# A change to a kernel

A Trainium2 kernel in raw Bass for eight cores. Each change is traced through the code before it is run; then its result is given, and at the end why.

## The inputs

From the reference program:

~~~python
kernel_name = 'mk_seq_postln_d1_jaxref_1024_66a343'
def setup_inputs(seed: int = 0):
    np.random.seed(seed)
    _w = jnp.asarray
    def _L0_attn_setup():
        import jax, jax.numpy as jnp
        import numpy as np
        B, N, D, H, BS = (4, 4096, 1024, 16, 64)
        key = jax.random.key(seed)
        ks = jax.random.split(key, 5)
        s = 0.02
        w = lambda k: jax.random.normal(k, (D, D), dtype=jnp.float32) * s
        return {'x': jax.random.normal(ks[0], (B, N, D), dtype=jnp.float32), 'Wq': w(ks[1]), 'bq': jnp.zeros((D,), jnp.float32), 'Wk': w(ks[2]), 'bk': jnp.zeros((D,), jnp.float32), 'Wv': w(ks[3]), 'bv': jnp.zeros((D,), jnp.float32), 'Wo': w(ks[4]), 'bo': jnp.zeros((D,), jnp.float32), 'global_indices': jnp.array([0, N // BS - 1], dtype=jnp.int32)}
    _L0_attn_in = _L0_attn_setup()
    def _L0_ffn_setup():
        import jax, jax.numpy as jnp
        import numpy as np
        B, S, D, H, E, K = (4, 2048, 1024, 4096, 4, 2)
        key = jax.random.key(seed)
        ks = jax.random.split(key, 7)
        s1 = 1.0 / np.sqrt(D)
        s2 = 1.0 / np.sqrt(H)
        return {'x': jax.random.normal(ks[0], (B, S, D), jnp.float32), 'w1': jax.random.uniform(ks[1], (E, D, H), jnp.float32, -s1, s1), 'b1': jax.random.uniform(ks[2], (E, H), jnp.float32, -s1, s1), 'w2': jax.random.uniform(ks[3], (E, H, D), jnp.float32, -s2, s2), 'b2': jax.random.uniform(ks[4], (E, D), jnp.float32, -s2, s2), 'wr': jax.random.uniform(ks[5], (D, E), jnp.float32, -s1, s1), 'br': jax.random.uniform(ks[6], (E,), jnp.float32, -s1, s1)}
    _L0_ffn_in = _L0_ffn_setup()
    _d = {
        "L0_attn_x": _L0_attn_in["x"],
        "L0_attn_Wq": _L0_attn_in["Wq"],
        "L0_attn_bq": _L0_attn_in["bq"],
        "L0_attn_Wk": _L0_attn_in["Wk"],
        "L0_attn_bk": _L0_attn_in["bk"],
        "L0_attn_Wv": _L0_attn_in["Wv"],
        "L0_attn_bv": _L0_attn_in["bv"],
        "L0_attn_Wo": _L0_attn_in["Wo"],
        "L0_attn_bo": _L0_attn_in["bo"],
        "L0_attn_global_indices": _L0_attn_in["global_indices"],
        "L0_ffn_w1": _L0_ffn_in["w1"],
        "L0_ffn_b1": _L0_ffn_in["b1"],
        "L0_ffn_w2": _L0_ffn_in["w2"],
        "L0_ffn_b2": _L0_ffn_in["b2"],
        "L0_ffn_wr": _L0_ffn_in["wr"],
        "L0_ffn_br": _L0_ffn_in["br"],
    }
    _x0 = _d["L0_attn_x"]
    _d["L0_attn_x"] = jax.random.normal(jax.random.fold_in(jax.random.key(seed), 1), (16, 2048, 1024), dtype=_x0.dtype)
    del _x0
    return _d
~~~

## The kernel

This version passes the check below. Parts that the changes do not touch are left out, as marked.

~~~python
from contextlib import ExitStack
import numpy as np
import concourse.bass as bass
import concourse.mybir as mybir
from concourse.bass_utils import run_bass_kernel_spmd
F32 = mybir.dt.float32
BF16 = mybir.dt.bfloat16
U32 = mybir.dt.uint32
AF = mybir.ActivationFunctionType
ALU = mybir.AluOpType
AX = mybir.AxisListType
N_CORES = 8
B_CORE = 2
SEQ = 2048
D = 1024
NH = 16
DH = 64
BS = 64
NB = SEQ // BS
E = 4
HID = 4096
TOK = B_CORE * SEQ
NPR = 8
NCH = SEQ // 128
NBLK = TOK // 128
TILE = 512
NFULL, NHALF = 14, 7
ORDER = ("F",) * NFULL + ("H",) * NHALF
NT = len(ORDER)
NQ = [4 if o == "F" else 2 for o in ORDER]
QC = [sum(NQ[:j]) for j in range(NT + 1)]
CS_HC = (1, 3, 4, 6, 7)
CAP = TOK
VT = 40
GROUPS = ((0, 8), (8, 8), (16, 8), (24, 6), (30, 2))
XLD = [(kind, NCH * b + c) for b in range(B_CORE) for kind in "wo" for c in range(NCH)]
XIDX = {key: i for i, key in enumerate(XLD)}
TRASH = 512
SEMS = (
    "const", "vi", "mqk", "cst_ld", "bo_ld", "bvb_ld", "wv_ld", "wo_ld", "wqk_ld0", "wqk_ld1",
    "xt_ld0", "xt_ld1", "xt_ld2", "xt_ld3", "bq8", "init_st", "wrb_ld", "rp_ld", "won_ld", "sm3", "wo_ps", "wow", "xws", "lg_ps", "lg_rd",
    "pp_ps0", "pp_ps1", "pp_ev0", "pp_ev1", "vg_cp", "g_cp", "gq_cp",
    "s_ps", "mx", "exp", "t_ps", "pt_ev", "pv_ps", "rz", "nrm", "ctx",
    "rmx", "rrz",
    "ct_ps", "ct_ev", "o_ps", "r_add", "bst", "agg", "lnv", "rstd", "nmr", "x1",
    "xr_ld0", "xr_ld1", "xr_ld2", "bo_s", "bo3", "cvt", "acc_st0", "acc_st1", "acc_st2", "xs_st0", "xs_st1",
    "rt", "rt_m", "rt_d", "rt_e", "rk_ps", "rt_i", "mc", "vt_st", "cn_ps", "idx", "cz",
    "cast0", "castr",
    "w1_ld0", "w1_ld1", "w1_ld2", "w1_ld3", "w1_ld4", "w1_ld5", "w1_ld6", "w1_ld7",
# ... lines 50 to 55 left out
def build_program(g_gather, g_keep):
    NK = len(g_keep)
    nc = bass.Bass("TRN2", target_bir_lowering=False)
    def hbm(name, shape, dt, kind="Internal"):
        return nc.dram_tensor(name, shape, dt, kind=kind).ap()
    IN = "ExternalInput"
# ... lines 62 to 87 left out
    S = {n: es.enter_context(nc.semaphore(n)) for n in SEMS}
    def sb(es_, name, shape, dtype):
        return es_.enter_context(nc.sbuf_tensor(name, shape, dtype))
    def psum(name, shape, dtype):
        return es.enter_context(nc.psum_tensor(name, shape, dtype))
# ... lines 93 to 120 left out
    wnew = sb(es, "wnew", [128, NT], U32)
    dum = sb(es, "dum", [1, 1], F32)
    tab = sb(es, "tab", [128, 2 * QC[NT]], U32)
    es_a = ExitStack()
# ... lines 125 to 128 left out
    V = sb(es_a, "V", [128, NCH * NH * 65], BF16)
    qT = [sb(es_a, f"qT{i}", [128, SEQ], BF16) for i in range(2)]
    wo = sb(es_a, "wo_sb", [128, 8 * D], BF16)
    ctx = sb(es_a, "ctx", [128, NCH * D], BF16)
    kTg = [sb(es_a, f"kTg{i}", [128, 128], BF16) for i in range(2)]
    qTg = [sb(es_a, f"qTg{i}", [128, 128], BF16) for i in range(2)]
# ... lines 135 to 150 left out
    with ExitStack() as e1:
        P = [sb(e1, f"P{i}", [128, 768], BF16) for i in range(3)]
        PT = [sb(e1, f"PT{i}", [128, 768], BF16) for i in range(2)]
        P_row = sb(e1, "P_row", [128, SEQ], BF16)
        PT_row = sb(e1, "PT_row", [128, SEQ], BF16)
        ntmp = [sb(e1, f"ntmp{i}", [128, 256], F32) for i in range(2)]
    es_a.close()
    wr_b = wv.bitcast(F32)
    won = ctx[:, 8 * D:16 * D]
    wrp = ctx.bitcast(F32)[:, 3584:3584 + 32]
    bop = ctx.bitcast(F32)[:, 3616:3624]
    sm = ctx.bitcast(F32)[:, 3624:3664]
    smr = ctx.bitcast(F32)[:, 3664:3704]
    sm3 = ctx[:, 7424:7544]
    wof = ctx.bitcast(F32)[:, 3800:3832]
    wor = ctx.bitcast(F32)[:, 3840:3872]
    vinit = junk.bitcast(U32)[:, 0:VT * 8]
    zrow = xb16[0]
    bo_b, bo_r = ctx.bitcast(F32)[:, 0:D], ctx.bitcast(F32)[:, D:2 * D]
    bo_p = [ctx[:, 4 * D:5 * D], ctx[:, 5 * D:6 * D], ctx[:, 6 * D:7 * D]]
    junkF = junk.bitcast(F32)
    es_f = ExitStack()
# ... lines 173 to 196 left out
    NPAIRS = NPR * B_CORE
    RANKS_AT = {}
    for g, (k0, nb) in enumerate(GROUPS):
        RANKS_AT.setdefault(min(k0 + nb, k0 - k0 % NCH + NCH - 1), []).append(g)
    def n_acc(i):
        return sum(1 for j in range(i % 3, i + 1, 3) if XLD[j][0] == "o")
    def next_rows(j, hf, q):
        n2 = NQ[j + 1] if j + 1 < NT else 0
        at = NQ[j] * hf + q
        return [q2 for q2 in range(n2) if max(0, 2 * NQ[j] - 1 - n2 + q2) == at]
    R1_STEP = {3: 0, 4: 1, 5: 2, 6: 3}
    R2_STEP = {7: 0, 8: 1, 9: 2, 10: 3}
    RT_STEP = {12: 0, 13: 1}
    RV_STEP = 15
    POS = {}
    nbank = [0, 0]
    def put(key, bank):
        POS[key] = (bank, nbank[bank])
        nbank[bank] += 1
    def kq_in_pair(n):
        return (n + 1) % NPR != 0
    def kq_part(n, c):
        m, s = (n + 1, c - 2) if c >= 2 else (n, c + 14)
        if m % NPR == 0 or m >= NPAIRS:
            return None
        return m, (s // 2) % 4, s // 8, s % 2
    def put_kq(n):
        for tt in range(4):
            put(("k", n, tt), 0)
            put(("q", n, tt), 1)
    def put_v(b):
        for c in range(NCH):
            put(("v", b, c, 0), 0)
            put(("v", b, c, 1), 1)
    put_kq(0)
    put_v(0)
    for n in range(NPAIRS):
        for c in range(NCH):
# ... lines 235 to 240 left out
            if NK and c in R2_STEP:
                put(("r2", n, 0, R2_STEP[c]), 1 if R2_STEP[c] < 3 else 0)
            if NK and c in RT_STEP:
                put(("rt", n, 0, RT_STEP[c]), 0)
# ... lines 245 to 257 left out
    def kq_col(t, which, dc):
        return wqk[t % 2][:, 1024 * which + 128 * dc:1024 * which + 128 * dc + 128]
    def vcol(c, h):
        return V[:, (NH * c + h) * 65:(NH * c + h) * 65 + 65]
    glob = set(g_keep)
    def plain_parts(c):
        keep = [g for g in (2 * c, 2 * c + 1) if g not in glob]
        if len(keep) == 2:
            return 0, 128
        if len(keep) == 0:
            return None
        return (0, 64) if keep[0] % 2 == 0 else (64, 128)
    def run_sync(sp):
        sp.dma_start(bqk[:, :], bqk_h).then_inc(S["cst_ld"], 16)
# ... lines 272 to 285 left out
        def load_x(i):
            if i >= 3:
                kind, k = XLD[i - 3]
                if kind == "w":
                    sp.wait_ge(S["xws"], E * (k + 1))
                else:
                    sp.wait_ge(S[f"acc_st{i % 3}"], 32 * n_acc(i - 3))
            k = XLD[i][1]
            sp.dma_start(xr[i % 3][:, :], x_h[128 * k:128 * k + 128, :]).then_inc(S[f"xr_ld{i % 3}"], 16)
# ... lines 295 to 313 left out
                    load_x(i + 3)
        sp.wait_ge(S["o_ps"], 2 * NBLK)
        sp.wait_ge(S["ct_ev"], NBLK)
        for i in range(3):
            sp.wait_ge(S[f"acc_st{i}"], 32 * n_acc(len(XLD) - 3 + (i - len(XLD)) % 3))
        for i in range(2):
            sp.wait_ge(S[f"xs_st{i}"], 16 * 16)
        sp.dma_start(b1a[:, :].rearrange("p (e k) -> p e k", k=32),
                     b1_h.rearrange("(e p) k -> p e k", p=128)).then_inc(S["b1a_ld"], 16)
        for i in range(32):
            e, k = i // 8, i % 8
            if i:
                sp.wait_ge(S["csm"], 8 * i)
            if i == 0:
                sp.wait_ge(S["cast0"], 16 * 16)
            if i == 8:
                sp.wait_ge(S["castr"], 48 * 16)
            sp.dma_start(w2c[:, :], w2s[k][128 * e:128 * e + 128, :]).then_inc(S["w2c_ld"], 16)
        sp.wait_ge(S["ft_ps"], QC[NT])
        sp.dma_start(b2sb, b2_h).then_inc(S["b2_ld"], 16)
        for i in range(4):
            sp.wait_ge(S[f"sc{i}"], 16 * len(range(i, 2 * QC[NT], 4)))
        sp.wait_ge(S["y_ps"], 2 * QC[NT])
        for g in range(8):
            for j in range(4):
                k = 4 * g + j
                for i in range(2):
                    sp.dma_start(tb[k][:, 512 * i:512 * i + 512],
                                 acc[i][128 * k:128 * k + 128, :]).then_inc(S[f"tl{g}"], 16)
        for k in range(NBLK):
            sp.wait_ge(S["t_y"], k + 1)
            sp.dma_start(y_h[128 * k:128 * k + 128, :], tb[k][:, :]).then_inc(S["y_st"], 16)
        sp.wait_ge(S["y_st"], 16 * NBLK)
    def run_gpsimd(gp):
        def load_wqk(n):
            if n >= 2:
                for w in range(2):
                    bank, m = POS[("kq"[w], n - 2, 3)]
                    gp.wait_ge(S[f"pp_ps{bank}"], m + 1)
            gp.dma_start(wqk[n % 2][:, :], wqk_h[n % NPR]).then_inc(S[f"wqk_ld{n % 2}"], 16)
        def load_xT(b):
            for t in range(4):
                gp.dma_start(xT[:, 4096 * t:4096 * t + 4096], xT_h[b][t]).then_inc(S[f"xt_ld{t}"], 16)
        load_wqk(0)
        load_xT(0)
        gp.dma_start(wv[:, :], wv_h).then_inc(S["wv_ld"], 16)
        gp.dma_start(bv_b[:, :], bv_h.partition_broadcast(128)).then_inc(S["bvb_ld"], 16)
        gp.memset(ones_bf[:, :], 1.0)
        gp.memset(ones32[:, :], 1.0)
        gp.memset(ident[:, :], 0.0)
        gp.memset(mq[:, :], 1.0)
        gp.memset(mk[:, :], -1e30)
        gp.memset(epsc[:, :], 1e-5)
        gp.memset(mcar[:, :], 0.0)
        gp.memset(mcar_bf[:, :], 0.0)
        for e in range(E):
            gp.memset(wts4[:, e:e + 1], float(E - e))
            gp.memset(ebase[:, e:e + 1], float(CAP * e))
        gp.memset(V[:, :].rearrange("p (c k) -> p c k", k=65)[:, :, 64:65], 1.0)
        gp.iota(k512[:, :], [[512, 8]], base=256, channel_multiplier=0, allow_small_or_imprecise_dtypes=True)
        gp.iota(iotu[:, 0:NFULL], [[2, NFULL]], base=0, channel_multiplier=0, allow_small_or_imprecise_dtypes=True)
        gp.iota(iotu[:, NFULL:NT], [[1, NHALF]], base=2 * NFULL, channel_multiplier=0,
                allow_small_or_imprecise_dtypes=True)
        for i, (d, de) in enumerate(((16, 1), (16, 1), (16, 1), (-48, -3), (16, 1), (16, 1), (16, 1), (16, 0))):
            gp.memset(bse[:, i:i + 1], float(d))
            gp.memset(bse[:, 8 + i:9 + i], float(de))
        gp.iota(iotp[:, :], [[0, 1]], base=0, channel_multiplier=1, allow_small_or_imprecise_dtypes=True)
        gp.iota(dd[:, :].rearrange("p (b k w) -> p b k w", k=2, w=2)[:, :, :, 0], [[128, NBLK], [0, 2]],
                base=0, channel_multiplier=1)
        gp.memset(zrow[:, :], 0.0)
        gp.memset(bo3[:, :], 0.0)
        gp.memset(vinit, 0).then_inc(S["vi"], 1)
        gp.wait_ge(S["vi"], 1)
        gp.iota(vinit.rearrange("p (t q w) -> p t q w", q=4, w=2)[:, :, :, 0], [[0, VT], [128, 4]],
                base=TOK, channel_multiplier=1).then_inc(S["vi"], 1)
        gp.affine_select(out=ident[:, :], in_=ident[:, :], compare_op=ALU.not_equal, fill=1.0,
                         base=0, pattern=[[-1, 128]], channel_multiplier=1)
        gp.affine_select(out=mq[:, :], in_=mq[:, :], compare_op=ALU.is_gt, fill=0.0,
                         base=1, pattern=[[1, 128]], channel_multiplier=-64).then_inc(S["mqk"], 1)
        gp.affine_select(out=mk[:, :], in_=mk[:, :], compare_op=ALU.is_gt, fill=0.0,
                         base=-191, pattern=[[1, 256]], channel_multiplier=192).then_inc(S["mqk"], 1)
        gp.wait_ge(S["mqk"], 2)
        gp.affine_select(out=mq[:, :], in_=mq[:, :], compare_op=ALU.is_gt, fill=0.0,
                         base=64, pattern=[[-1, 128]], channel_multiplier=64)
        gp.affine_select(out=mk[:, :], in_=mk[:, :], compare_op=ALU.is_gt, fill=0.0,
                         base=256, pattern=[[-1, 256]], channel_multiplier=-192)
        gp.affine_select(out=ltri[:, :], in_=ones_bf[:, :], compare_op=ALU.is_gt, fill=0.0,
                         base=0, pattern=[[1, 128]], channel_multiplier=-1).then_inc(S["const"], 1)
        jobs = [(w, s, k, e) for e in range(E) for k in range(8)
                for w, s in ((w1_h, w1s), (w2_h, w2s))]
        def cast(i):
            src, dst, k, e = jobs[i]
            gp.dma_start(dst[k][128 * e:128 * e + 128, :],
                         src[k][128 * e:128 * e + 128, :]).then_inc(S["cast0" if e == 0 else "castr"], 16)
        load_wqk(1)
        gp.dma_start(won, won_h).then_inc(S["won_ld"], 16)
        gp.dma_start(wo[:, :], wo_h).then_inc(S["wo_ld"], 16)
        for b in range(B_CORE):
            for pr in range(NPR):
                n = NPR * b + pr
                gp.wait_ge(S["s_ps"], 16 * n + 1)
                if n + 2 < NPAIRS:
                    load_wqk(n + 2)
                if pr == NPR - 1 and b + 1 < B_CORE:
                    bank, m = POS[("q", n, 3)]
                    gp.wait_ge(S[f"pp_ps{bank}"], m + 1)
                    load_xT(b + 1)
                    gp.wait_ge(S["xws"], E * NCH * (b + 1))
                    gp.dma_start(wv[:, :], wv_h).then_inc(S["wv_ld"], 16)
                for i in range(4):
                    cast(4 * n + i)
            for g, (k0, nb) in enumerate(GROUPS):
                if k0 // NCH == b:
                    gp.wait_ge(S["rt_i"], g + 1)
                    gp.wait_ge(S["init_st"], 64)
                    for j in range(2 * k0, 2 * (k0 + nb)):
                        gp.indirect_dma_start(vt, bass.IndirectOffsetOnAxis(ap=slot[:, j:j + 1], axis=0),
                                              dd[:, 2 * j:2 * j + 2], None).then_inc(S["vt_st"], 16)
        def load_tab(j):
            gp.indirect_dma_start(tab[:, 2 * QC[j]:2 * QC[j + 1]], None, vt8 if NQ[j] == 4 else vt4,
                                  bass.IndirectOffsetOnAxis(ap=vidx[:, j:j + 1], axis=0)).then_inc(S["tab_ld"], 16)
        def load_rows(j):
            gp.wait_ge(S["tab_ld"], 16 * (j + 1))
            if j:
                gp.wait_ge(S["ft_ps"], QC[j])
            for q in range(NQ[j]):
                t = 2 * (QC[j] + q)
                gp.indirect_dma_start(xg[:, D * q:D * q + D], None, xs,
                                      bass.IndirectOffsetOnAxis(ap=tab[:, t:t + 1], axis=0)
                                      ).then_inc(S["xg_ld"], 16)
        def load_b1(j):
            if j:
                gp.wait_ge(S["h_act"], 32 * (j - 1) + 1)
            gp.indirect_dma_start(b1g[j % 2][:, :], None, b1_h,
                                  bass.IndirectOffsetOnAxis(ap=widx[:, j:j + 1], axis=0)).then_inc(S["b1_ld"], 16)
        def load_w(dst, srcs, sem, k, j):
            gp.indirect_dma_start(dst[:, 4096 * k:4096 * k + 4096], None, srcs[k],
                                  bass.IndirectOffsetOnAxis(ap=wnew[:, j:j + 1], axis=0),
                                  bounds_check=last_w, oob_is_err=False).then_inc(S[f"{sem}{k}"], 16)
        last_w = gp.snap(gp.to_reg(128 * E - 1))
        gp.wait_ge(S["idx"], 1)
        gp.wait_ge(S["cast0"], 16 * 16)
        gp.wait_ge(S["castr"], 48 * 16)
        gp.wait_ge(S["o_ps"], 2 * NBLK)
        for i in range(3):
            gp.wait_ge(S[f"acc_st{i}"], 32 * n_acc(len(XLD) - 3 + (i - len(XLD)) % 3))
        for i in range(2):
            gp.wait_ge(S[f"xs_st{i}"], 16 * 16)
        load_w(w1sb, w1s, "w1_ld", 0, 0)
        gp.wait_ge(S["vt_st"], 16 * 64)
        load_tab(0)
        load_b1(0)
        load_rows(0)
        for k in range(1, 8):
            load_w(w1sb, w1s, "w1_ld", k, 0)
        for k in range(4):
            load_w(w2sb, w2s, "w2_ld", k, 0)
        for j in range(NT):
            if j:
                gp.wait_ge(S["y_ps"], 2 * QC[j])
            for k in range(4, 8):
                load_w(w2sb, w2s, "w2_ld", k, j)
            if j + 1 < NT:
                load_tab(j + 1)
                load_rows(j + 1)
                load_b1(j + 1)
                for k in range(8):
                    gp.wait_ge(S["h_ps"], 32 * j + 4 * k + 4)
                    load_w(w1sb, w1s, "w1_ld", k, j + 1)
            for hf in range(2):
                for q in range(NQ[j]):
                    s = 2 * QC[j] + NQ[j] * hf + q
                    gp.wait_ge(S["y_ev"], s + 1)
                    if s:
                        gp.wait_ge(S[f"sc{(s - 1) % 4}"], 16 * ((s - 1) // 4 + 1))
                    t = 2 * (QC[j] + q)
                    gp.indirect_dma_start(
                        acc[hf], bass.IndirectOffsetOnAxis(ap=tab[:, t:t + 1], axis=0),
                        ysb[s % 4][:, :], None, compute_op=ALU.add).then_inc(S[f"sc{s % 4}"], 16)
                if hf == 0 and j + 1 < NT:
                    gp.wait_ge(S["y_ps"], 2 * QC[j] + NQ[j])
                    for k in range(4):
                        load_w(w2sb, w2s, "w2_ld", k, j + 1)
        gp.wait_ge(S["cs_ev"], 2)
        for k in range(NBLK):
            if k % 4 == 0:
                gp.wait_ge(S[f"tl{k // 4}"], 16 * 8)
            gp.tensor_tensor(tb[k][:, 512:1024], tb[k][:, 512:1024], csum[:, 512:1024],
                             ALU.add).then_inc(S["t_adp"], 1)
    def run_tensor(pe):
        pe.wait_ge(S["const"], 1)
        def claim(key):
            bank, m = POS[key]
            if m:
                pe.wait_ge(S[f"pp_ev{bank}"], m)
            return bank
        def kq_half(n, tt, which, half):
            if which == 0 and tt == 0:
                pe.wait_ge(S[f"wqk_ld{n % 2}"], 16 * (n // 2 + 1))
            if which == 0 and n % NPR == 0:
                pe.wait_ge(S[f"xt_ld{tt}"], 16 * (n // NPR + 1))
            if half == 0:
# ... lines 516 to 522 left out
        def kq_tile(n, tt, which):
            kq_half(n, tt, which, 0)
            kq_half(n, tt, which, 1)
        def v_tile(b, c, half):
            bank = claim(("v", b, c, half))
            if c == 0 and half == 0:
                pe.wait_ge(S["wv_ld"], 16 * (b + 1))
            for dc in range(8):
                o = 4096 * (c // 4) + 512 * dc + 128 * (c % 4)
                mm = pe.matmul(psP[bank][:, :], xT[:, o:o + 128],
                               wv[:, D * dc + 512 * half:D * dc + 512 * half + 512], start=dc == 0, stop=dc == 7)
            mm.then_inc(S[f"pp_ps{bank}"], 1)
        def scores(n, c):
            G = 16 * n + c
# ... lines 537 to 546 left out
            if G >= 2:
                pe.wait_ge(S["exp"], G - 1)
            lo = 128 * c
            parts = ((0, lo, 256),) if c < NCH - 1 else ((0, lo, 128), (128, 0, 128))
            for i, (at, k0, w) in enumerate(parts):
                for u in range(2):
                    o = 1024 * (G % 2) + 512 * u + at
# ... lines 554 to 563 left out
        def turn(n, c):
            G = 16 * n + c
# ... lines 566 to 576 left out
        def values(n, c):
            G = 16 * n + c
            pe.wait_ge(S["pt_ev"], G + 1)
            if G:
                pe.wait_ge(S["nrm"], G)
            if c == 0:
                pe.wait_ge(S["vg_cp"], n // NPR + 1)
# ... lines 584 to 595 left out
        def row_scores(n, i, j, again):
            bank = claim((("r1", "r2")[again], n, i, j))
            if again == 0 and j == 0 and i == 0:
                pe.wait_ge(S["gq_cp"], n + 1)
            for u in range(2):
                mm = pe.matmul(psP[bank][64 * u:64 * u + 64, :], qTg[n % 2][64 * u:64 * u + 64, 64 * i:64 * i + 64],
                               kT[n % 2][64 * u:64 * u + 64, 512 * j:512 * j + 512], start=True, stop=True)
            mm.then_inc(S[f"pp_ps{bank}"], 1)
        def row_turn(n, i, half):
            bank = claim(("rt", n, i, half))
            for j in (2 * half, 2 * half + 1):
                bank2, m2 = POS[("r2", n, i, j)]
                pe.wait_ge(S[f"pp_ev{bank2}"], m2 + 1)
            for j in range(8):
                ci = 8 * half + j
                mm = pe.matmul(psPb[bank][:, 128 * j:128 * j + 128], P_row[:, 128 * ci:128 * ci + 128],
                               ident[:, :], start=True, stop=True, is_transpose=True)
            mm.then_inc(S[f"pp_ps{bank}"], 1)
        def row_values(n, i):
            bank = claim(("rv", n, i))
            for half in range(2):
                bank2, m2 = POS[("rt", n, i, half)]
                pe.wait_ge(S[f"pp_ev{bank2}"], m2 + 1)
            for u in range(2):
                for ci in range(16):
                    mm = pe.matmul(psP[bank][64 * u:64 * u + 64, 0:65],
                                   PT_row[:, 128 * ci + 64 * u:128 * ci + 64 * u + 64],
                                   vcol(ci, 2 * (n % NPR) + u), start=ci == 0, stop=ci == 15)
            mm.then_inc(S[f"pp_ps{bank}"], 1)
        def ctx_turn(k):
            b, c = k // NCH, k % NCH
            if c == 0:
                pe.wait_ge(S["ctx"], 128 * (b + 1))
                pe.wait_ge(S["pt_ev"], 128 * (b + 1))
                if NK:
# ... lines 631 to 634 left out
            for f in range(8):
                mm = pe.matmul(psT[:, 128 * f:128 * f + 128], ctx[:, D * c + 128 * f:D * c + 128 * f + 128],
                               ident[:, :], start=True, stop=True, is_transpose=True)
            mm.then_inc(S["ct_ps"], 1)
        def out_proj(k):
            c = k % NCH
# ... lines 641 to 643 left out
            if c < 2:
                pe.wait_ge(S["exp"], 128 * (k // NCH + 1))
            else:
                pe.wait_ge(S["r_add"], 2 * (k - 1))
            if k == 0:
# ... lines 649 to 665 left out
        def ranks(g):
# ... lines 667 to 670 left out
            k0, nb = GROUPS[g]
            pe.wait_ge(S["nrm"], 128 * (k0 // NCH + 1))
            pe.wait_ge(S["lg_rd"], min(k0 + nb + 1, k0 - k0 % NCH + NCH))
            pe.matmul(psV[:, 0:4 * nb], ltri[:, :], msel[:, 0:4 * nb], start=True, stop=False)
# ... lines 675 to 747 left out
        def rows_turn(j, q):
            pe.wait_ge(S["xg_ld"], 16 * QC[j + 1])
            if QC[j] + q:
                pe.wait_ge(S["ft_ev"], QC[j] + q)
            else:
                pe.wait_ge(S["ct_ev"], NBLK)
            for dc in range(8):
                mm = pe.matmul(psT[:, 128 * dc:128 * dc + 128], xg[:, D * q + 128 * dc:D * q + 128 * dc + 128],
                               ident[:, :], start=True, stop=True, is_transpose=True)
            mm.then_inc(S["ft_ps"], 1)
# ... lines 758 to 799 left out
    def run_scalar(ac):
        def q_evac(n, tt):
            bank, m = POS[("q", n, tt)]
            ac.wait_ge(S[f"pp_ps{bank}"], m + 1)
            if n == 0 and tt == 0:
                ac.wait_ge(S["bq8"], 1)
            cut = 0 if tt else 64
            if tt == 0:
                ac.activation(qT[n % 2][:, SEQ - 64:SEQ], psP[bank][:, 0:64], AF.Identity,
                              bias=bq8[:, n % NPR:n % NPR + 1], scale=0.125)
            ac.activation(qT[n % 2][:, 512 * tt + cut - 64:512 * tt + 448], psP[bank][:, cut:512], AF.Identity,
                          bias=bq8[:, n % NPR:n % NPR + 1], scale=0.125).then_inc(S[f"pp_ev{bank}"], 1)
        def k_evac(n, tt):
            bank, m = POS[("k", n, tt)]
            ac.wait_ge(S[f"pp_ps{bank}"], m + 1)
            ac.activation(kT[n % 2][:, 512 * tt:512 * tt + 512], psP[bank][:, :], AF.Identity,
                          bias=bqk[:, 8 + n % NPR:9 + n % NPR]).then_inc(S[f"pp_ev{bank}"], 1)
        def soft(n, c):
            G = 16 * n + c
            ac.wait_ge(S["mx"], G + 1)
            if G >= 3:
                ac.wait_ge(S["t_ps"], G - 2)
            for u in range(2):
                o = 1024 * (G % 2) + 512 * u
                ac.activation(P[G % 3][:, 384 * u:384 * u + 256], psS[:, o:o + 256], AF.Exp,
                              bias=nmx[G % 3][:, u:u + 1])
                a = ac.activation(P[G % 3][:, 384 * u + 256:384 * u + 384], psS[:, o + 256:o + 384], AF.Exp,
                                  bias=nmx[G % 3][:, 2 + u:3 + u])
            a.then_inc(S["exp"], 1)
        def turned(n, c):
            G = 16 * n + c
            ac.wait_ge(S["t_ps"], G + 1)
            if G >= 2:
                ac.wait_ge(S["pv_ps"], G - 1)
            ac.activation(PT[G % 2][:, :], psT[:, 0:768], AF.Copy).then_inc(S["pt_ev"], 1)
        def row_soft(n, i, j):
            R = NK * n + i
            if j == 0:
                ac.wait_ge(S["rmx"], R + 1)
                if R:
                    before = (n, i - 1) if i else (n - 1, NK - 1)
                    for half in range(2):
                        bank, m = POS[("rt", *before, half)]
# ... lines 843 to 850 left out
        for b in range(B_CORE):
# ... lines 852 to 872 left out
            def ctx_turned(k):
                ac.wait_ge(S["ct_ps"], k + 1)
                if k >= 2:
                    ac.wait_ge(S["o_ps"], 2 * (k - 1))
                ac.activation(ctxT[k % 2][:, :], psT[:, :], AF.Copy).then_inc(S["ct_ev"], 1)
# ... lines 878 to 901 left out
        ac.activation(gb1a[:, :], b1a[:, :], AF.Gelu).then_inc(S["gb1a"], 1)
        for j in range(NT):
            w = 128 * NQ[j]
            ac.wait_ge(S["b1_ld"], 16 * (j + 1))
            if j >= 2:
                ac.wait_ge(S["h_sub"], 32 * (j - 1))
            ac.activation(gb1[j % 2][:, :], b1g[j % 2][:, :], AF.Gelu).then_inc(S["gb1"], 1)
            for hc in range(32):
                m = 32 * j + hc
                ac.wait_ge(S["h_ps"], m + 1)
                if hc == 0 and j:
                    ac.wait_ge(S["y_ps"], 2 * QC[j])
                ac.activation(hT[:, TILE * hc:TILE * hc + w], psS[:, 512 * (m % 4):512 * (m % 4) + w], AF.Gelu,
                              bias=b1g[j % 2][:, hc:hc + 1]).then_inc(S["h_act"], 1)
        for half in range(2):
            ac.wait_ge(S["cs_ps"], half + 1)
            ac.activation(csum[:, 512 * half:512 * half + 512], psS[:, 512 * half:512 * half + 512],
                          AF.Copy).then_inc(S["cs_ev"], 1)
        for k in range(NBLK):
            i = k % 2
            ac.wait_ge(S["t_agg"], k + 1)
            ac.activation(mv[i][:, 2:3], mv[i][:, 1:2], AF.Ln, bias=epsc[:, :]).then_inc(S["t_ln"], 1)
            ac.wait_ge(S["t_ln"], k + 1)
            ac.activation(mv[i][:, 2:3], mv[i][:, 2:3], AF.Exp, scale=-0.5).then_inc(S["t_rs"], 1)
            ac.wait_ge(S["t_rs"], k + 1)
            ac.activation(mv[i][:, 3:4], mv[i][:, 0:1], AF.Copy, scale=mv[i][:, 2:3]).then_inc(S["t_nm"], 1)
            ac.wait_ge(S["t_nm"], 2 * k + 1)
            ac.activation(mv[i][:, 3:4], mv[i][:, 3:4], AF.Copy, scale=-1.0).then_inc(S["t_nm"], 1)
            ac.wait_ge(S["t_nm"], 2 * k + 2)
            ac.activation(tb[k][:, :], tb[k][:, :], AF.Identity, bias=mv[i][:, 3:4],
                          scale=mv[i][:, 2:3]).then_inc(S["t_y"], 1)
    def run_vector(v):
        n_rt = 0
        def k_evac(n, tt):
            bank, m = POS[("k", n, tt)]
            v.wait_ge(S[f"pp_ps{bank}"], m + 1)
            v.tensor_scalar(kT[n % 2][:, 512 * tt:512 * tt + 512], psP[bank][:, :],
                            bqk[:, 8 + n % NPR:9 + n % NPR], None, ALU.add).then_inc(S[f"pp_ev{bank}"], 1)
        def gq_copies(n):
            bank, m = POS[("q", n, 3)]
            v.wait_ge(S[f"pp_ev{bank}"], m + 1)
            for i, g in enumerate(g_keep):
                cp = v.tensor_copy(qTg[n % 2][:, 64 * i:64 * i + 64], qT[n % 2][:, 64 * g:64 * g + 64])
            cp.then_inc(S["gq_cp"], 1)
        def g_copies(n):
            bank, m = POS[("k", n, 3)]
            v.wait_ge(S[f"pp_ev{bank}"], m + 1)
            for i, g in enumerate(g_gather):
                r = (g + 1) % NB
                cp = v.tensor_copy(kTg[n % 2][:, 64 * i:64 * i + 64], kT[n % 2][:, 64 * r:64 * r + 64])
            cp.then_inc(S["g_cp"], 1)
        def v_evac(b, c):
            for half in range(2):
                bank, m = POS[("v", b, c, half)]
                v.wait_ge(S[f"pp_ps{bank}"], m + 1)
                v.tensor_tensor(
                    V[:, 65 * (NH * c + 8 * half):65 * (NH * c + 8 * half + 8)].rearrange(
                        "p (h k) -> p h k", k=65)[:, :, 0:64],
                    psP[bank][:, :].rearrange("p (h k) -> p h k", k=64),
                    bv_b[:, 512 * half:512 * half + 512].rearrange("p (h k) -> p h k", k=64),
                    ALU.add).then_inc(S[f"pp_ev{bank}"], 1)
        def vg_copies(b):
            for half in range(2):
                bank, m = POS[("v", b, NCH - 1, half)]
                v.wait_ge(S[f"pp_ev{bank}"], m + 1)
            for i, g in enumerate(g_gather):
                r = (g + 1) % NB
                cp = v.tensor_copy(vg[64 * i:64 * i + 64, :],
                                   V[64 * (r % 2):64 * (r % 2) + 64, 65 * NH * (r // 2):65 * NH * (r // 2 + 1)])
            cp.then_inc(S["vg_cp"], 1)
        def maxes(n, c):
            G = 16 * n + c
            v.wait_ge(S["s_ps"], G + 1)
            if G >= 3:
                v.wait_ge(S["exp"], G - 2)
            s3 = psS[:, 1024 * (G % 2):1024 * (G % 2) + 1024].rearrange("p (u k) -> p u k", k=512)
            v.reduce_max(nmx[G % 3][:, 0:2], s3[:, :, 0:256], AX.X, negate=True)
            v.reduce_max(nmx[G % 3][:, 2:4], s3[:, :, 256:384], AX.X, negate=True).then_inc(S["mx"], 1)
        def normal(n, c):
            G = 16 * n + c
            v.wait_ge(S["pv_ps"], G + 1)
            o4 = psV[:, 0:260].rearrange("p (k w) -> p k w", w=65)
            if G:
                v.wait_ge(S["nrm"], G)
            v.reciprocal(rzt[:, :].unsqueeze(2), o4[:, :, 64:65]).then_inc(S["rz"], 1)
            v.wait_ge(S["rz"], G + 1)
            if G >= 2:
                v.wait_ge(S["ctx"], G - 1)
            v.tensor_tensor(ntmp[G % 2][:, :].rearrange("p (k w) -> p k w", w=64), o4[:, :, 0:64],
                            rzt[:, :].unsqueeze(2).broadcast_to([128, 4, 64]), ALU.mult).then_inc(S["nrm"], 1)
            v.wait_ge(S["nrm"], G + 1)
            parts = plain_parts(c)
            pr = n % NPR
            if c == 0 and n == NPR:
                v.wait_ge(S["ct_ps"], NCH)
            if parts is None:
                v.memset(dum[:, :], 0.0).then_inc(S["ctx"], 1)
            else:
                lo, hi = parts
                t4 = ntmp[G % 2][lo:hi, :].rearrange("p (u s w) -> p u s w", s=2, w=64)
                v.tensor_tensor(ctx[lo:hi, D * c + 128 * pr:D * c + 128 * pr + 128].rearrange(
                    "p (u w) -> p u w", w=64), t4[:, :, 0, :], t4[:, :, 1, :], ALU.add).then_inc(S["ctx"], 1)
        def row_max(n, i, j):
            R = NK * n + i
            bank, m = POS[("r1", n, i, j)]
            v.wait_ge(S[f"pp_ps{bank}"], m + 1)
            v.reduce_max(rmx4[:, j:j + 1], psP[bank][:, :], AX.X).then_inc(S[f"pp_ev{bank}"], 1)
            if j == 3:
                v.wait_ge(S[f"pp_ev{bank}"], m + 1)
                if R >= 2:
                    before = divmod(R - 2, NK)
                    for j2 in (2, 3):
                        bank2, m2 = POS[("r2", *before, j2)]
                        v.wait_ge(S[f"pp_ev{bank2}"], m2 + 1)
                v.reduce_max(rnmx[:, R % 2:R % 2 + 1], rmx4[:, :], AX.X, negate=True).then_inc(S["rmx"], 1)
        def row_turned(n, i, half):
            R = NK * n + i
            bank, m = POS[("rt", n, i, half)]
            v.wait_ge(S[f"pp_ps{bank}"], m + 1)
            if R:
                before = (n, i - 1) if i else (n - 1, NK - 1)
                bank2, m2 = POS[("rv", *before)]
                v.wait_ge(S[f"pp_ps{bank2}"], m2 + 1)
            v.tensor_copy(PT_row[:, 1024 * half:1024 * half + 1024], psPb[bank][:, :]).then_inc(S[f"pp_ev{bank}"], 1)
        def row_normal(n, i):
            R, g = NK * n + i, g_keep[i]
            bank, m = POS[("rv", n, i)]
            v.wait_ge(S[f"pp_ps{bank}"], m + 1)
            v.reciprocal(rrzt[:, :], psP[bank][:, 64:65]).then_inc(S["rrz"], 1)
            v.wait_ge(S["rrz"], R + 1)
            for u in range(2):
                o = D * (g // 2) + 128 * (n % NPR) + 64 * u
                cp = v.tensor_scalar(ctx[64 * (g % 2):64 * (g % 2) + 64, o:o + 64],
                                     psP[bank][64 * u:64 * u + 64, 0:64], rrzt[64 * u:64 * u + 64, :], None, ALU.mult)
            cp.then_inc(S[f"pp_ev{bank}"], 1)
        def x_router(b, m):
            k, e = NCH * b + m // E, m % E
            i = XIDX["w", k]
            v.wait_ge(S[f"xr_ld{i % 3}"], 16 * (i // 3 + 1))
            if m == 0:
                v.wait_ge(S["wrb_ld"], 16 * (b + 1))
            if k == 0 and e == 0:
                v.wait_ge(S["init_st"], 64)
            else:
                v.wait_ge(S["xws"], E * k + e)
            v.scalar_tensor_tensor(junk[:, :], xr[i % 3][:, :], 1.0, wr_b[:, D * e:D * e + D], ALU.mult,
                                   ALU.mult, accum_out=xw[:, E * k + e:E * k + e + 1]).then_inc(S["xws"], 1)
        def in_three(parts, x, rest):
            for i in range(3):
                step(v.tensor_copy(parts[i], rest if i else x))
                if i < 2:
                    step(v.tensor_tensor(rest, rest if i else x, parts[i], ALU.subtract))
        def router_small():
            v.wait_ge(S["rp_ld"], 32)
            step(v.tensor_copy(sm[:, 0:32], wrp))
            w3 = wrp.rearrange("p (c e) -> p e c", e=E)
            step(v.reduce_sum(sm[:, 32:36], w3, AX.X))
            b3 = smr[:, 0:32].rearrange("p (e c) -> p e c", c=8)
            step(v.tensor_tensor(b3, w3, bop.unsqueeze(1).broadcast_to([128, E, 8]), ALU.mult))
            step(v.reduce_sum(sm[:, 36:40], b3, AX.X))
            in_three([sm3[:, 40 * i:40 * i + 40] for i in range(3)], sm, smr)
            v.memset(dum[:, :], 0.0).then_inc(S["sm3"], 1)
        def router_out():
            v.wait_ge(S["wo_ps"], 1)
            step(v.reduce_sum(wof.rearrange("p (c e) -> p c e", e=E),
                              psV[:, 320:416].rearrange("p (c s e) -> p c e s", s=3, e=E), AX.X))
            step(v.reduce_sum(wb[:, :], psV[:, 416:440].rearrange("p (s k) -> p k s", s=3), AX.X))
            w4 = wow[:, :].rearrange("p (c s e) -> p s c e", s=3, e=E)
            in_three([w4[:, i] for i in range(3)], wof.rearrange("p (c e) -> p c e", e=E),
                     wor.rearrange("p (c e) -> p c e", e=E))
            v.memset(dum[:, :], 0.0).then_inc(S["wow"], 1)
        def step(op):
            nonlocal n_rt
            op.then_inc(S["rt"], 1)
            n_rt += 1
            v.wait_ge(S["rt"], n_rt)
        def choose(g):
            k0, nb = GROUPS[g]
            if g:
                v.wait_ge(S["rk_ps"], g)
                v.wait_ge(S["rt_i"], g)
                v.wait_ge(S["rt_e"], g)
            v.wait_ge(S["lg_rd"], k0 + nb)
            v.wait_ge(S["rstd"], k0 + nb)
            def be(t):
                return t[:, 0:E * nb].rearrange("p (b e) -> p b e", e=E)
            def wide(t):
                return t[:, 0:nb].unsqueeze(2).broadcast_to([128, nb, E])
            def each(t):
                return t[:, 0:E].unsqueeze(1).broadcast_to([128, nb, E])
            L, eq, sel1, L2, sel2, _ = rtt
            m1, mx, m2, mx2, df, e2, r1, g2 = rts
            m4 = mva[:, 4 * k0:4 * (k0 + nb)].rearrange("p (b w) -> p b w", w=4)
            q = slice(E * k0, E * (k0 + nb))
            step(v.tensor_tensor(L[:, 0:E * nb], lgr[:, q], xw[:, q], ALU.add))
            step(v.tensor_tensor(be(L), be(L), each(wb[:, E:2 * E]), ALU.add))
            step(v.tensor_tensor(be(L2), m4[:, :, 0:1].broadcast_to([128, nb, E]), each(wb), ALU.mult))
            step(v.tensor_tensor(be(L), be(L), be(L2), ALU.subtract))
            step(v.tensor_tensor(be(L), be(L), m4[:, :, 2:3].broadcast_to([128, nb, E]), ALU.mult))
            step(v.tensor_tensor(be(L), be(L), each(br_b), ALU.add))
            step(v.reduce_max(m1[:, 0:nb], be(L), AX.X))
            step(v.tensor_tensor(be(eq), be(L), wide(m1), ALU.is_ge))
            step(v.tensor_tensor(be(eq), be(eq), each(wts4), ALU.mult))
            step(v.reduce_max(mx[:, 0:nb], be(eq), AX.X))
            step(v.tensor_tensor(be(sel1), be(eq), wide(mx), ALU.is_ge))
            step(v.scalar_tensor_tensor(L2[:, 0:E * nb], sel1[:, 0:E * nb], -1e30, L[:, 0:E * nb], ALU.mult, ALU.add))
            step(v.reduce_max(m2[:, 0:nb], be(L2), AX.X))
            step(v.tensor_tensor(be(eq), be(L2), wide(m2), ALU.is_ge))
            step(v.tensor_tensor(be(eq), be(eq), each(wts4), ALU.mult))
            step(v.reduce_max(mx2[:, 0:nb], be(eq), AX.X))
            step(v.tensor_tensor(be(sel2), be(eq), wide(mx2), ALU.is_ge))
            v.tensor_tensor(msel[:, 0:E * nb], sel1[:, 0:E * nb], sel2[:, 0:E * nb], ALU.add).then_inc(S["rt_m"], 1)
            v.tensor_tensor(df[:, 0:nb], m2[:, 0:nb], m1[:, 0:nb], ALU.subtract).then_inc(S["rt_d"], 1)
        def place(g):
            k0, nb = GROUPS[g]
            def be(t):
                return t[:, 0:E * nb].rearrange("p (b e) -> p b e", e=E)
            L, eq, sel1, L2, sel2, vs = rtt
            m1, mx, m2, mx2, df, e2, r1, g2 = rts
            v.wait_ge(S["rt_e"], g + 1)
            step(v.tensor_scalar(r1[:, 0:nb], e2[:, 0:nb], 1.0, None, ALU.add))
            step(v.reciprocal(r1[:, 0:nb], r1[:, 0:nb]))
            step(v.tensor_tensor(g2[:, 0:nb], e2[:, 0:nb], r1[:, 0:nb], ALU.mult))
# ... lines 1125 to 1128 left out
            step(v.tensor_tensor(be(vs), psV[:, 0:E * nb].rearrange("p (b e) -> p b e", e=E),
                                 ebase[:, :].unsqueeze(1).broadcast_to([128, nb, E]), ALU.add))
            step(v.tensor_tensor(L[:, 0:E * nb], sel1[:, 0:E * nb], vs[:, 0:E * nb], ALU.mult))
            step(v.reduce_sum(m1[:, 0:nb], be(L), AX.X))
# ... lines 1133 to 1137 left out
            step(v.reduce_sum(mx[:, 0:E], msel[:, 0:E * nb].rearrange("p (b e) -> p e b", e=E), AX.X))
            step(v.tensor_tensor(mcar[:, :], mcar[:, :], mx[:, 0:E], ALU.add))
            v.tensor_copy(mcar_bf[:, :], mcar[:, :]).then_inc(S["mc"], 1)
            v.wait_ge(S["mc"], g + 1)
        v.wait_ge(S["cst_ld"], 32)
        v.tensor_scalar(bq8[:, :], bqk[:, 0:8], 0.125, None, ALU.mult).then_inc(S["bq8"], 1)
        for tt in range(4):
            k_evac(0, tt)
# ... lines 1146 to 1151 left out
        for i in range(3):
            rest = bo_r if i else bo_b
            v.tensor_copy(bo_p[i], rest).then_inc(S["bo_s"], 1)
            v.wait_ge(S["bo_s"], 2 * i + 1)
# ... lines 1156 to 1163 left out
        for b in range(B_CORE):
# ... lines 1165 to 1201 left out
            for c in range(NCH):
# ... lines 1203 to 1213 left out
                for half in range(2):
                    v.wait_ge(S["o_ps"], 2 * k + half + 1)
                    o = 1024 * (c % 2) + 512 * half
                    t = xr[x % 3][:, 512 * half:512 * half + 512]
                    v.tensor_tensor(t, psS[:, o:o + 512], t, ALU.add).then_inc(S["r_add"], 1)
                    v.wait_ge(S["r_add"], 2 * k + half + 1)
                    if k >= 2 and half == 0:
# ... lines 1221 to 1241 left out
        step(v.reduce_sum(ln[:, 0:E], c48, AX.X))
        step(v.tensor_scalar(ln[:, 0:E], ln[:, 0:E], 2.0, None, ALU.mult))
        step(v.scalar_tensor_tensor(ln[:, E:8], ln[:, 0:E], 256.0, ne[:, 0:E], ALU.mult, ALU.is_lt))
        l24 = ln[:, :].rearrange("p (g e) -> p g e", e=E)
        u24 = cum[:, :].rearrange("p (g e) -> p g e", e=E)
        step(v.tensor_copy(u24[:, :, 0:1], l24[:, :, 0:1]))
        for i in range(1, E):
            step(v.tensor_tensor(u24[:, :, i:i + 1], u24[:, :, i - 1:i], l24[:, :, i:i + 1], ALU.add))
        step(v.tensor_scalar(cum[:, E:8], cum[:, E:8], cum[:, E - 1:E], None, ALU.add))
        step(v.tensor_tensor(dl[:, :], bse[:, 0:8], ln[:, :], ALU.subtract))
        step(v.tensor_tensor(dl[:, 3:7], dl[:, 3:7], ln[:, 0:E], ALU.add))
        step(v.tensor_tensor(dl[:, 4:8], dl[:, 4:8], ln[:, 0:E], ALU.subtract))
        GE3 = junkF[:, 0:8 * NT].rearrange("p (j s) -> p j s", s=8)
        T3 = junkF[:, 8 * NT:16 * NT].rearrange("p (j s) -> p j s", s=8)
        EJ, WI = rtt[1][:, 0:NT], rtt[2][:, 0:NT]
# ... lines 1257 to 1259 left out
        step(v.reduce_sum(WI, T3, AX.X))
        step(v.tensor_scalar(WI, WI, 128.0, iotp[:, 0:1], ALU.mult, ALU.add))
        step(v.tensor_copy(widx[:, :], WI))
        WN = rtt[3][:, 0:NT]
        step(v.tensor_copy(WN[:, 0:1], WI[:, 0:1]))
        step(v.tensor_tensor(WN[:, 1:NT], WI[:, 1:NT], WI[:, 0:NT - 1], ALU.is_equal))
        step(v.scalar_tensor_tensor(WN[:, 1:NT], WN[:, 1:NT], float(128 * E), WI[:, 1:NT], ALU.mult, ALU.add))
        step(v.tensor_copy(wnew[:, :], WN))
        step(v.tensor_tensor(T3, GE3, dl[:, :].unsqueeze(1).broadcast_to([128, NT, 8]), ALU.mult))
        step(v.reduce_sum(EJ, T3, AX.X))
        step(v.tensor_tensor(EJ, EJ, iotu[:, :], ALU.add))
        step(v.tensor_scalar(EJ[:, 0:NFULL], EJ[:, 0:NFULL], 64.0, iotp[:, 0:1], ALU.mult, ALU.add))
        step(v.tensor_scalar(EJ[:, NFULL:NT], EJ[:, NFULL:NT], 128.0, iotp[:, 0:1], ALU.mult, ALU.add))
        v.tensor_copy(vidx[:, :], EJ).then_inc(S["idx"], 1)
        def rows_turned(j, q):
            v.wait_ge(S["ft_ps"], QC[j] + q + 1)
            if q == 0 and j:
                v.wait_ge(S["h_ps"], 32 * j)
            v.tensor_copy(xTf[:, :].rearrange("p (c t) -> p c t", t=TILE)[:, :, 128 * q:128 * q + 128],
                          psT[:, :].rearrange("p (c t) -> p c t", t=128)).then_inc(S["ft_ev"], 1)
# ... lines 1280 to 1288 left out
        for j in range(NT):
            w = 128 * NQ[j]
            v.wait_ge(S["gb1"], j + 1)
            for hc in range(32):
                m = 32 * j + hc
                v.wait_ge(S["h_act"], m + 1)
                t = hT[:, TILE * hc:TILE * hc + w]
                v.tensor_scalar(t, t, gb1[j % 2][:, hc:hc + 1], None, ALU.subtract).then_inc(S["h_sub"], 1)
                if j and NQ[j] == 4 and hc % 8 in CS_HC and n_cs < 256:
                    i, r = n_cs // 8, n_cs % 8
# ... lines 1299 to 1301 left out
                    if n_cs == 0:
                        v.wait_ge(S["gb1a"], 1)
                        v.wait_ge(S["cz"], 1)
                    else:
                        v.wait_ge(S["csm"], n_cs)
                    col = 32 * e + 8 * (k % 4) + r
                    a = cacc[:, 512 * (k // 4):512 * (k // 4) + 512]
                    v.scalar_tensor_tensor(a, w2c[:, 512 * r:512 * r + 512], gb1a[:, col:col + 1], a, ALU.mult,
                                           ALU.add).then_inc(S["csm"], 1)
                    n_cs += 1
            for hf in range(2):
                for q in range(NQ[j]):
# ... lines 1314 to 1317 left out
                    g = 2 * (QC[j] + q) + 1
                    v.tensor_scalar(ysb[s % 4][:, :], psP[s % 2][:, :], gateF[:, g:g + 1], None,
                                    ALU.mult).then_inc(S["y_ev"], 1)
                    for q2 in next_rows(j, hf, q):
# ... lines 1322 to 1324 left out
        for k in range(NBLK):
            i = k % 2
            if k % 4 == 0:
                v.wait_ge(S[f"tl{k // 4}"], 16 * 8)
            v.tensor_tensor(tb[k][:, 0:512], tb[k][:, 0:512], csum[:, 0:512], ALU.add).then_inc(S["t_add"], 1)
            if k >= 2:
                v.wait_ge(S["t_y"], k - 1)
# ... lines 1332 to 1345 left out
def _gi_semantics(gi, nb):
    gi = [int(v) for v in np.asarray(gi).tolist()]
    wrapped = [v + nb if v < 0 else v for v in gi]
    g_gather = [min(max(v, 0), nb - 1) for v in wrapped]
    g_keep = sorted({v for v in wrapped if 0 <= v < nb})
    return g_gather, g_keep
def kernel(L0_attn_x, L0_attn_Wq, L0_attn_bq, L0_attn_Wk, L0_attn_bk,
# ... lines 1353 to 1356 left out
    B = x.shape[0]
    g_gather, g_keep = _gi_semantics(L0_attn_global_indices, NB)
    nc = build_program(g_gather, g_keep)
    def f32(a):
        return np.ascontiguousarray(a, dtype=np.float32)
    def by_part(w):
        w = f32(w).T.reshape(8, 128, D)
        return f32(w.transpose(1, 0, 2))
# ... lines 1365 to 1396 left out
~~~

## The check

Each version is built for the chip and then run in the instruction-level simulator with its race detector on. The run must end, and the outputs must be finite and agree with the reference within bounds. A version can fail by a data race, a semaphore race, a deadlock, NaN or inf, wrong values, a read of memory that it has not written, or a refusal by the build. The simulator fills memory that was never written with NaN and refuses most reads of bytes that still belong to an earlier tile.

## Change 1, to the kernel above

~~~diff
--- before.py
+++ after.py
@@ -401,6 +401,23 @@
                          base=0, pattern=[[1, 128]], channel_multiplier=-1).then_inc(S["const"], 1)
         jobs = [(w, s, k, e) for e in range(E) for k in range(8)
                 for w, s in ((w1_h, w1s), (w2_h, w2s))]
+        def add_up(n, c):
+            G = 16 * n + c
+            gp.wait_ge(S["nrm"], G + 1)
+            if G:
+                gp.wait_ge(S["ctx"], G)
+            parts = plain_parts(c)
+            pr = n % NPR
+            if c == 0 and n == NPR:
+                gp.wait_ge(S["ct_ps"], NCH)
+                gp.wait_ge(S["vt_st"], 32 * NCH)
+            if parts is None:
+                gp.memset(dum[:, :], 0.0).then_inc(S["ctx"], 1)
+            else:
+                lo, hi = parts
+                t4 = ntmp[G % 2][lo:hi, :].rearrange("p (u s w) -> p u s w", s=2, w=64)
+                gp.tensor_tensor(ctx[lo:hi, D * c + 128 * pr:D * c + 128 * pr + 128].rearrange(
+                    "p (u w) -> p u w", w=64), t4[:, :, 0, :], t4[:, :, 1, :], ALU.add).then_inc(S["ctx"], 1)
         def cast(i):
             src, dst, k, e = jobs[i]
             gp.dma_start(dst[k][128 * e:128 * e + 128, :],
@@ -422,6 +439,8 @@
                     gp.dma_start(wv[:, :], wv_h).then_inc(S["wv_ld"], 16)
                 for i in range(4):
                     cast(4 * n + i)
+                for c in range(NCH):
+                    add_up(n, c)
             for g, (k0, nb) in enumerate(GROUPS):
                 if k0 // NCH == b:
                     gp.wait_ge(S["rt_i"], g + 1)
@@ -989,18 +1008,6 @@
                 v.wait_ge(S["ctx"], G - 1)
             v.tensor_tensor(ntmp[G % 2][:, :].rearrange("p (k w) -> p k w", w=64), o4[:, :, 0:64],
                             rzt[:, :].unsqueeze(2).broadcast_to([128, 4, 64]), ALU.mult).then_inc(S["nrm"], 1)
-            v.wait_ge(S["nrm"], G + 1)
-            parts = plain_parts(c)
-            pr = n % NPR
-            if c == 0 and n == NPR:
-                v.wait_ge(S["ct_ps"], NCH)
-            if parts is None:
-                v.memset(dum[:, :], 0.0).then_inc(S["ctx"], 1)
-            else:
-                lo, hi = parts
-                t4 = ntmp[G % 2][lo:hi, :].rearrange("p (u s w) -> p u s w", s=2, w=64)
-                v.tensor_tensor(ctx[lo:hi, D * c + 128 * pr:D * c + 128 * pr + 128].rearrange(
-                    "p (u w) -> p u w", w=64), t4[:, :, 0, :], t4[:, :, 1, :], ALU.add).then_inc(S["ctx"], 1)
         def row_max(n, i, j):
             R = NK * n + i
             bank, m = POS[("r1", n, i, j)]
~~~

### Trace

1. Hunks in order.
 - Hunk 1 defines `add_up(n, c)` on GpSimd: it waits on `nrm`, `ctx`, and, at n = 8, c = 0, on `ct_ps` and `vt_st`. It reads `ntmp[G % 2]`, writes `ctx` (or `dum`) and increments `ctx`.
 - Hunk 2 calls `add_up(n, c)` for c = 0..15 in GpSimd's pair loop, after `load_wqk(n + 2)`, the pr = 7 reload block and four `cast`s.
 - Hunk 3 removes from `normal` on Vector the wait `nrm >= G + 1`, the wait `ct_ps >= NCH` and the add with its `ctx` increment.

2. Operand legality. `ntmp` is SBUF F32 [128, 256] and `ctx` is SBUF BF16. Neither is PSUM, the memory GpSimd cannot reach. `t4[:, :, 0, :]` is [p, 2, 64] and the output is [p, 2, 64]. All three start on the same partition. `NB` = 32 and the indices are [0, 4096 // 64 - 1] = [0, 63], so `g_keep` = [0] (63 is out of range) and `g_gather` = [0, 31]. `plain_parts(0)` gives (64, 128) and every other c gives (0, 128), so the `dum` branch is never built.

3. Does the add read finished `ntmp`? Vector writes `ntmp[G % 2]` and increments `nrm`; `add_up` waits `nrm >= G + 1`. At G = 0 that is 1, at G = 37 it is 38, and at G = 255 it is 256. Overwriting is guarded by `if G >= 2: v.wait_ge(S["ctx"], G - 1)`: `normal` at G = 2 needs `ctx` at 1, so the add of G = 0 has read slot 0. Both directions are ordered.

4. Does removing Vector's wait `nrm >= G + 1` expose `rzt`? The next `normal` holds `if G: v.wait_ge(S["nrm"], G)` ahead of its reciprocal, so the old multiply has read `rzt` first. The `nrm` waits on PE keep their meaning.

5. Is `ctx` as a count single-valued? All increments now come from GpSimd, and `if G: gp.wait_ge(S["ctx"], G)` puts each add after its predecessor. Each Q7 core handles its own 16 partitions for inputs and output, so no add reads what another core wrote.

6. The removed `ct_ps` wait also stood ahead of Vector's `row_normal` writes to `ctx`. Could `row_normal(8, 0)` overwrite rows still being turned for batch 0? Its columns are `ctx[0:64, 0:128]`. It waits for `pp_ps` of `row_values(8, 0)`, a PE matmul behind the batch 0 turns, and the Trainium skill states that matmuls start and complete in program order. Vector has also waited `o_ps >= 2 * k + half + 1` for k up to 15. For the plain rows, `add_up(8, 0)` carries `ct_ps >= 16` itself. The rows of `row_normal` and of the adds are disjoint: 0-63 against 64-127 in c = 0.

7. Aliases of `ctx` (`bo_b`, `won`, `wof`) are used in the prologue. The old writes sat on Vector after `normal`'s multiply; the new ones start after the same multiply's `nrm`, so anything Vector had waited for still precedes them.

8. New `vt_st` wait: 32 * 16 = 512. Groups (0, 8) and (8, 8) issue 16 scatters each, 32 * 16 = 512. They are issued by this queue before n = 8, so the value is reachable, given `rt_i` of 2 as before.

9. Now progress. Vector's `normal(G)` for G >= 2 needs `ctx >= G - 1`, the add of G - 2, which sits on GpSimd behind that pair's waits. For an ordinary pair, n = 4: GpSimd has done adds through G = 63, waits `s_ps >= 65`, then `load_wqk(6)` waits for ("q", 4, 3). `kq_part(3, c)` serves m = 4 for c >= 2, and `kq_part(4, c)` gives m = 4 with s = 14, 15 for c = 0, 1, so that tile ends near c = 1 of pair 4. Vector can run `normal` at G = 64 and 65 with adds through 63 alone. PE only stalls at values of c = 3. The wait is met, though with a window of about two steps.

10. Pair n = 7, GpSimd's order: `s_ps >= 113`, `load_wqk(9)`, `pp_ps` for ("q", 7, 3), `load_xT(1)`, then `gp.wait_ge(S["xws"], E * NCH * (b + 1))`, which is 64, then the `wv` load, casts, and only then `add_up(7, 0)`. The first two are met as in step 9. What about `xws` = 64? It is incremented solely by `x_router(0, m)`, m = 0..63, on Vector. Vector meanwhile can pass `normal` at G = 112 and 113, but at G = 114 it waits `ctx >= 113`, the add of G = 112, which lies behind the `xws` wait. So every one of the 64 `x_router` calls must precede `normal(7, 2)` in Vector's queue.

11. Where are those calls? They sit in Vector's left-out lines in the batch loop. Printed facts: 64 calls per batch, index m running over a whole batch, each call a 1024-element pass chained by `xws`, and 8 pairs of 16 steps. An even spread is 8 per pair; it would put m = 56..63 inside pair 7, most of them after c = 2. Then Vector waits for `ctx` = 113, GpSimd waits for `xws` = 64, and PE stops on `nrm`: a closed cycle. If instead all calls finish before pair 7, or in its first two steps, the wait is met. In the earlier version no add stood behind the same wait, so it did not set this limit on placement. The printed lines do not settle it.

12. Does the batch boundary add another cycle? GpSimd waits `rt_i` = 2 before batch 1's adds. Vector can run `normal` through G = 129 without them, and `RANKS_AT` places group 1 at k = 15, within the output phase of batch 0. `choose` and `place` calls are in left-out lines; a cycle needs `place(1)` to come after `normal(8, 2)`, which looks unlikely.

13. Weighing: data ordering, counts and operand rules all close. The exposed place is pair 7, where adds that Vector needs at its third step stand behind a wait on Vector's own `x_router` work. An even spread of that work makes the block certain on every schedule; only an early finish escapes. The forecast is a hang, held with moderate confidence because the placement is not printed.

Verdict before the run: it deadlocks (chance of passing: 40 in 100).

### Result

The version passed the check. It also gave the right result on a Trainium2 chip.

## Why change 1 passed

A near version failed with a data race:

~~~text
RaceCondition: Serialization hazard (Pool instruction with Q7 core 4 reading SBUF partitions 64-79 then Pool instruction with Q7 core 0 reading SBUF partitions 64-79): the earlier instruction completes at semaphore $171 >= 512 and engine Pool has only waited for $171 >= 0 when the current instruction issues; two Q7 cores both reading, or both writing, the same 16 SBUF partitions at the same time can corrupt data and hang the Pool engine (seen on trn2 hardware). Make the Pool engine wait for the earlier instruction's completion before it issues the current one.
Earlier instruction:
[cut]
~~~

From that version to this one:

~~~diff
--- before.py
+++ after.py
@@ -411,4 +411,5 @@
             if c == 0 and n == NPR:
                 gp.wait_ge(S["ct_ps"], NCH)
+                gp.wait_ge(S["vt_st"], 32 * NCH)
             if parts is None:
                 gp.memset(dum[:, :], 0.0).then_inc(S["ctx"], 1)
~~~

The place most likely to break is the first Pool add of batch 1. There `plain_parts(0)` gives (64, 128), so `add_up(8, 0)` reads `ntmp[G % 2][lo:hi, :]` from partition 64. In a Pool compute instruction the Q7 cores are counted from the operand's start partition, so core 0 takes partitions 64-79. Ahead of it on the same queue, with only `load_wqk(10)` and four `cast` DMAs between, stand the batch 0 scatters on `vt`, whose `slot` operand starts at partition 0, so there core 4 takes 64-79. Program order does not hold one core for another.

`gp.wait_ge(S["vt_st"], 32 * NCH)` closes this. Groups (0, 8) and (8, 8) issue 16 scatters each, and 32 × 16 = 512. The near version lacked only that line, and its message names core 4 then core 0 reading 64-79, with an earlier instruction complete at `>= 512` and Pool having waited only for 0. The earlier instruction's text is cut, but 512 is the count to which the last scatter of batch 0 brings `vt_st`, and a wait for that count on that semaphore is all that the passing version adds.

From add to add, where the start moves between 64 and 0, `gp.wait_ge(S["ctx"], G)` waits for the previous add. The batch 1 scatters are followed by `gp.wait_ge(S["vt_st"], 16 * 64)` before `load_tab(0)`. The kernel before the change did this add on Vector, so no Q7 core was involved.

The trace in hindsight. Step 11 went wrong. It found that the printed lines do not place the `x_router` calls, yet step 13 forecast a hang from "an even spread is 8 per pair", a layout no printed line supports. The run ended, so `xws` reached 64 while `normal` could still advance. The dependency in step 10 is real; a schedule that closes it was supposed, not shown.

Step 5 is false for c = 0: "Each Q7 core handles its own 16 partitions" holds for a start of 0, while `ntmp[G % 2][lo:hi, :]` with lo = 64 gives partitions 64-79 to core 0. The conclusion survives because Vector, not a Q7 core, writes `ntmp`, and because the `ctx` wait orders each add after the one before; it does not rest on that mapping.

Step 8 checked `vt_st >= 512` only for being reachable and never asked what it orders. The diff itself showed it: nothing in `add_up` reads `vt`, so that wait had to serve the neighbouring Pool instructions. Step 12 closed on "looks unlikely" rather than on a line.

To carry over. When work moves to GpSimd with operands starting at a nonzero partition, map Q7 cores to partitions for each neighbouring Pool instruction, indirect DMAs included, and find the completion wait between any two whose cores share 16 partitions.
